# A change to a kernel

A Trainium2 kernel in raw Bass. Each change is traced through the code before it is run; then its result is given, and at the end why.

## The inputs

From the reference program:

~~~python
kernel_name = 'mk_decoder_preln_d2_seqx_r8_209ff1'
~~~

The reference program's inputs, by name, type and shape:

~~~text
x: float32 [64, 128, 128]
ctx_1024: float32 [64, 77, 128]
fside_BxSxS2_0: float32 [64, 128, 77]
mask_BxSxS2_ik1: int32 [64, 128, 77]
L0_attn_w_q: float32 [128, 128]
L0_attn_w_k: float32 [128, 128]
L0_attn_w_v: float32 [128, 128]
L0_attn_w_o: float32 [128, 128]
L0_xattn_wq_k: float32 [128, 128]
L0_xattn_wq_b: float32 [128]
L0_xattn_wk_k: float32 [128, 128]
L0_xattn_wk_b: float32 [128]
L0_xattn_wv_k: float32 [128, 128]
L0_xattn_wv_b: float32 [128]
L0_xattn_wo_k: float32 [128, 128]
L0_xattn_wo_b: float32 [128]
L0_ffn_gate_w: float32 [512, 128]
L0_ffn_up_w: float32 [512, 128]
L0_ffn_down_w: float32 [128, 512]
L0_ffn_s_in: float32 [1]
L0_ffn_s_in_down: float32 [1]
L1_attn_Wk: float32 [128, 128]
L1_attn_bk: float32 [128]
L1_attn_Wq: float32 [128, 128]
L1_attn_bq: float32 [128]
L1_attn_Wv: float32 [128, 128]
L1_attn_bv: float32 [128]
L1_attn_Wp: float32 [128, 128]
L1_attn_bp: float32 [128]
L1_xattn_qkv_w: float32 [384, 128]
L1_xattn_qkv_b: float32 [384]
L1_xattn_sa_out_w: float32 [128, 128]
L1_xattn_sa_out_b: float32 [128]
L1_xattn_in_proj_w: float32 [384, 128]
L1_xattn_in_proj_b: float32 [384]
L1_xattn_mha_out_w: float32 [128, 128]
L1_xattn_mha_out_b: float32 [128]
L1_xattn_lin1_w: float32 [512, 128]
L1_xattn_lin1_b: float32 [512]
L1_xattn_lin2_w: float32 [128, 512]
L1_xattn_lin2_b: float32 [128]
L1_xattn_ln1_g: float32 [128]
L1_xattn_ln1_b: float32 [128]
L1_xattn_ln2_g: float32 [128]
L1_xattn_ln2_b: float32 [128]
L1_xattn_ln3_g: float32 [128]
L1_xattn_ln3_b: float32 [128]
L1_ffn_router_w: float32 [128, 8]
L1_ffn_router_b: float32 [8]
L1_ffn_w_c_fc: float32 [8, 128, 512]
L1_ffn_b_c_fc: float32 [8, 1, 512]
L1_ffn_w_gate: float32 [8, 128, 512]
L1_ffn_b_gate: float32 [8, 1, 512]
L1_ffn_w_c_proj: float32 [8, 512, 128]
L1_ffn_b_c_proj: float32 [8, 1, 128]
~~~

## The kernel

This version passes the check below. Parts that the changes do not touch are left out, as marked.

~~~python
from contextlib import ExitStack, contextmanager
import numpy as np
import concourse.bass as bass
from concourse import mybir
ALU = mybir.AluOpType
ACT = mybir.ActivationFunctionType
F32 = mybir.dt.float32
BF16 = mybir.dt.bfloat16
F16 = mybir.dt.float16
I32 = mybir.dt.int32
U32 = mybir.dt.uint32
AX_X = mybir.AxisListType.X
N_EXPERT = 8
CAPACITY = 38
P = 128
C = 128
QUAD = 4
STREAMS = 2
PER_ITER = QUAD * STREAMS
STEP = 32
# ... lines 21 to 23 left out
NCTX = 77
# ... lines 25 to 35 left out
class Core:
    def __init__(self, nc, ctx, n_batch):
        self.nc, self.ctx, self.n_batch = nc, ctx, n_batch
        self.homes = {turn: [nc.alloc_semaphore(f"{turn}_{k}").num for k in range(n)]
                      for turn, n in (("even", N_EVEN), ("odd", N_ODD))}
        self.loop_end = (n_batch // PER_ITER - 1) * STEP + 2
    def sb(self, name, shape, dt=F32):
        return self.ctx.enter_context(self.nc.sbuf_tensor(name, shape, dt))
    @contextmanager
    def _from(self, address):
        before, self.nc.sbuf_base = self.nc.sbuf_base, address
        yield
        self.nc.sbuf_base = before
    def place(self, address):
        self.ctx.enter_context(self._from(address))
    def x_cols(self, i, s, b=0, n=1):
        return self.x[:, bass.ds((i - 1) * (PER_ITER * C // STEP) + (s * QUAD + b) * C, n * C)]
class Stage:
    def __init__(self, core, name, place, before):
        self.core, self.name, self.place, self.before = core, name, place, before
        self.nums = core.homes["odd" if place % 2 else "even"]
        self.every, self.from_one = [], []
    def sem(self, name, counted=False):
        sem = bass.SemaphoreHandle(f"{self.name}_{name}", self.nums[len(self.every)])
# ... lines 60 to 64 left out
        for sem in self.from_one:
# ... lines 66 to 71 left out
    def last(self, engine, name):
        engine.wait_ge(self.named[name], 1 + UNIT * (self.core.n_batch // QUAD))
# ... lines 74 to 80 left out
def sems(stage, names, plain=""):
    made = {n: stage.sem(n, counted=True) for n in names.split()}
    made.update({n: stage.sem(n) for n in plain.split()})
    stage.named = made
    return made
class Chain:
    def __init__(self, stage, name, per_iter=0):
        self.sem, self.per_iter, self.count, self.base = stage.sem(name), per_iter, 0, 0
# ... lines 89 to 94 left out
    def last(self, engine, ins):
        self.link(engine, ins, self.per_iter - self.count)
# ... lines 97 to 104 left out
class LayerNorm:
    def __init__(self, stage, prefix):
        core = self.core = stage.core
# ... lines 108 to 114 left out
    def statistics(self, dve, i, source):
        for s in range(STREAMS):
            for b in range(QUAD):
                ins = dve.bn_stats(self.stats[s][:, b, :], source(s, b))
        ins.then_inc(self.stats_done, STEP)
        dve.wait_ge(self.stats_done, i + STEP)
        dve.memset(self.spare[:], 0.0)
        for s in range(STREAMS):
            for b in range(QUAD):
                ins = dve.bn_aggr(self.mv[s][:, b, :], self.stats[s][:, b, :])
            ins.then_inc(self.mv_done, UNIT)
# ... lines 126 to 147 left out
    def rsqrt(self, pool, i, s):
        pool.wait_ge(self.mv_done, i + UNIT * (s + 1))
        pool.tensor_scalar(self.ve[s][:], self.mv[s][:, :, 1], LN_EPS, None, ALU.add).then_inc(self.ve_done, UNIT)
        pool.wait_ge(self.ve_done, i + UNIT * (s + 1))
        pool.tensor_tensor(self.rstd[s][:], self.ve[s][:], self.core.minus_half[:, 0:QUAD],
                           ALU.pow).then_inc(self.rstd_done, UNIT)
# ... lines 154 to 161 left out
def quad_cols(core, q, b=0, n=1):
# ... lines 163 to 188 left out
class QuadNorm:
    def __init__(self, stage, prefix):
        core = self.core = stage.core
# ... lines 192 to 198 left out
    def statistics(self, dve, q, source):
        for b in range(QUAD):
            ins = dve.bn_stats(self.stats[q.s][:, b, :], source(b))
        ins.then_inc(self.stats_done, UNIT)
        dve.wait_ge(self.stats_done, q.at + UNIT)
        dve.memset(self.spare[:], 0.0)
        for b in range(QUAD):
            ins = dve.bn_aggr(self.mv[q.s][:, b, :], self.stats[q.s][:, b, :])
        ins.then_inc(self.mv_done, UNIT)
    def rsqrt(self, pool, q):
        pool.wait_ge(self.mv_done, q.at + UNIT)
        pool.tensor_scalar(self.ve[q.s][:], self.mv[q.s][:, :, 1], LN_EPS, None, ALU.add).then_inc(self.ve_done, UNIT)
        pool.wait_ge(self.ve_done, q.at + UNIT)
        pool.tensor_tensor(self.rstd[q.s][:], self.ve[q.s][:], self.core.minus_half[:, 0:QUAD],
                           ALU.pow).then_inc(self.rstd_done, UNIT)
# ... lines 214 to 219 left out
def l0_attention(core, psum, before):
    nc = core.nc
    H, DH = 16, 8
# ... lines 223 to 232 left out
    stage = Stage(core, "a0", 1, before)
    sem = sems(stage, "xn xnT_ps xnT qk_ps v_ps v_evac qk_evac sq ss qk_n hi lo parts kqT_ps kqT s_ps "
                           "tanh p masked pvh_ps pv n_ps rden y yT_ps yT o_ps x_out", "zeros zeros1 ones")
    ln = QuadNorm(stage, "a0ln")
    xn = [core.sb(f"a0_xn{s}", [P, QUAD, C]) for s in range(2)]
# ... lines 238 to 244 left out
    DV = DH + 1
    VW = 32 + DV
# ... lines 247 to 256 left out
    K_BANK = (ODD, EVEN, ODD, EVEN)
# ... lines 258 to 264 left out
    def vector(dve):
        def statistics(q):
            if isinstance(q.at, int) and q.at == 1:
                dve.wait_ge(core.x_first, 16)
            if isinstance(q.at, int) and q.at == 1 + 2 * UNIT:
                dve.wait_ge(core.x_in, 16 * (core.n_batch // PER_ITER - 1))
            ln.statistics(dve, q, lambda b: quad_cols(core, q, b))
        def normalise(q, c):
            if c:
                dve.wait_ge(sem["xnT_ps"], c.at + UNIT)
            ln.apply(dve, q, lambda b: quad_cols(core, q, b), lambda b: xn[q.s][:, b, :], sem["xn"])
# ... lines 276 to 376 left out
        return dict(run=run)
# ... lines 378 to 409 left out
        return dict(run=run)
    def scalar(act):
# ... lines 412 to 422 left out
        def input_copy(q, c):
            act.wait_ge(sem["xnT_ps"], q.at + UNIT)
            if c:
                act.wait_ge(sem["v_ps"], c.at + UNIT)
            act.copy(xnT[q.s][:], psum[:, EVEN, :]).then_inc(sem["xnT"], UNIT)
# ... lines 428 to 475 left out
        return dict(run=run)
    def tensor(pe):
        def turn_input(q):
            pe.wait_ge(sem["xn"], q.at + UNIT)
            for b in range(QUAD):
                ins = pe.transpose(psum[:, EVEN, b * P:(b + 1) * P], xn[q.s][:, b, :], core.ident)
            ins.then_inc(sem["xnT_ps"], UNIT)
# ... lines 483 to 496 left out
        def keys(q, n):
            pe.wait_ge(sem["parts"], q.at + UNIT)
            bank = psum[:, K_BANK[n], :].bitcast(F16)
            for w in range(2):
                for g in range(JH):
                    at = (n * JH + g) * P
                    ins = pe.transpose(bank[:, (w * JH + g) * P:(w * JH + g + 1) * P],
                                       parts[1 - w][:].rearrange("p h c d -> p (h c d)")[:, at:at + P], core.ident_half[:])
            ins.then_inc(sem["kqT_ps"], UB)
# ... lines 506 to 626 left out
        return dict(run=run)
    stage.vector, stage.gpsimd, stage.scalar, stage.tensor = vector, gpsimd, scalar, tensor
    stage.x_out = sem["x_out"]
    return stage
def host_constants():
# ... lines 632 to 650 left out
    place, at, cols = {}, 0, []
    for name, a in parts.items():
        a = np.ascontiguousarray(a, dtype=np.float32)
        place[name] = (at, a.shape[1])
        at += a.shape[1]
        cols.append(a)
    return place, np.ascontiguousarray(np.concatenate(cols, axis=1))
# ... lines 658 to 677 left out
def prepare(core, psum, inp):
    nc = core.nc
    core.w, core.b = {}, {}
    place, n_const = core.const_place
# ... lines 682 to 685 left out
    core.ident, core.turn, core.until = tables["ident"], tables["turn"], tables["until"]
    core.cos_k, core.sin_k, core.cos_q, core.sin_q = (tables[n] for n in ("cos_k", "sin_k", "cos_q", "sin_q"))
    core.slot, core.expert = tables["slot"], tables["expert"]
    core.head_mask = {8: tables["mask8"], 16: tables["mask16"]}
    core.minus_half = core.sb("minus_half", [P, QUAD * 32])
    core.ident16 = core.sb("ident16", [P, P], BF16)
    core.ident_half = core.sb("ident_half", [P, P], F16)
    core.ones16 = core.sb("ones16", [P, P], BF16)
    core.one = core.sb("one", [P, 1])
    core.until16 = core.sb("until16", [P, P], BF16)
    core.ones = core.sb("ones", [P, P])
    core.far = core.sb("far", [P, P // 2], F16)
    core.bo_rows = core.sb("bo_rows", [P, C], BF16)
    core.kbias_cols = core.sb("kbias_cols", [P, 4])
    core.kbias2_cols = core.sb("kbias2_cols", [P, 2])
    core.bvo_rows = core.sb("bvo_rows", [P, C], BF16)
    core.lin1_bias = core.sb("lin1_bias", [P, 4])
# ... lines 703 to 706 left out
        core.w[name] = wT[:, at[0] * P:(at[-1] + 1) * P]
    for name in DIRECT:
        core.w[name] = core.sb(f"w_{name}", [P, C])
    core.w["router"] = core.sb("w_router", [P, N_EXPERT])
    for name in ("l1a_qJ", "l1a_kJ", "l1a_vp", "x_vo", "x_q"):
        core.w[name] = core.sb(f"w_{name}", [P, C])
# ... lines 713 to 715 left out
        core.b[name] = core.sb(f"b_{name}", [P, n])
    for name in ("l1a_bvp", "x_bvo", "x_plus2", "x_plus3"):
        core.b[name] = core.sb(f"b_{name}", [P, C])
    core.bias_col = core.sb("bias_col", [P, P])
    core.bias_at, at = {}, 0
    for name, _, n in BIAS_ROWS:
        core.bias_at[name] = at
        at += n
    n_rows = at
    core.rot_bias = core.sb("rot_bias", [P, 2])
    core.scaled_bias = core.sb("scaled_bias", [P, 2])
    core.wq16 = core.sb("wq16", [P, 12 * P], BF16)
    core.alpha = core.sb("alpha", [P, 3])
    core.free = nc.sbuf_base
    stage = Stage(core, "su", 0, None)
    sem = sems(stage, "", "q_in w_in small_in raw_in zero consts T_ps T_copied fold_ps max_ps diag max_bc ident16 "
                           "max scaled grid rowT_ps rowT wq_ready qT_ps bvb done bo bvo folded")
# ... lines 733 to 774 left out
    for name, r, n in BIAS_ROWS:
        flat = inp[name]
        if len(flat.shape) == 3:
            flat = flat.rearrange("e a f -> (e a f)")
        flat = flat.rearrange("(r c) -> r c", c=P)
# ... lines 780 to 965 left out
    stage.sync, stage.gpsimd, stage.scalar, stage.tensor, stage.vector, stage.over = sync, gpsimd, scalar, tensor, vector, over
    return stage
def l0_cross(core, psum, before, inp):
    nc = core.nc
    H, DH, J = 16, 8, 4
    W = J * NCTX
    VW = 32 + DH
# ... lines 973 to 975 left out
    stage = Stage(core, "x0", 2, before)
    sem = sems(stage, "xn xnT_ps xnT q_ps qT ctxT_ps ctxT kT_ps kexp v_ps v neg s_ps max sub exp sum rden gated "
                           "weighted pT_ps pT pv_ps yT o_ps x_out stats mean ve rstd shift",
               "ctx_in0 ctx_in1 gate_in0 gate_in1 mask_in0 mask_in1 blank")
    sb = lambda n, shape, dt=F32: core.sb(f"x0_{n}", shape, dt)
    pair = lambda n, shape, dt=F32: [sb(f"{n}{s}", shape, dt) for s in range(2)]
# ... lines 982 to 985 left out
    xn, xnT = sb("xn", [P, QUAD, C]), sb("xnT", [P, QUAD * P])
    qT, kexp = pair("qT", [P, QUAD * P]), pair("kexp", [P, QUAD, J, NCTX])
    cx, ctxT = pair("ctx", [NCTX, QUAD, C]), sb("ctxT", [P, QUAD * NCTX])
# ... lines 989 to 1016 left out
    def tensor(pe):
        def turn_input(q):
            pe.wait_ge(sem["xn"], q.at + UNIT)
            pe.wait_ge(sem["kexp"], q.at + UNIT)
            for b in range(QUAD):
                ins = pe.transpose(psum[:, MISC, b * P:(b + 1) * P], xn[:, b, :], core.ident)
            ins.then_inc(sem["xnT_ps"], UNIT)
# ... lines 1024 to 1033 left out
                pe.wait_ge(sem["qT"], h.at + UNIT)
# ... lines 1035 to 1037 left out
        def keys(q):
            pe.wait_ge(sem["ctxT"], q.at + UNIT)
            pe.matmul(psum[:, MISC, 0:QUAD * NCTX], core.w["l0x_k"][:], ctxT[:], start=True,
                      stop=True).then_inc(sem["kT_ps"], UNIT)
# ... lines 1042 to 1049 left out
                pe.wait_ge(sem["qT"], q.at + UNIT)
                pe.wait_ge(sem["kexp"], q.at + UNIT)
# ... lines 1052 to 1149 left out
        return dict(run=run)
    def scalar(act):
# ... lines 1152 to 1155 left out
            act.copy(ctxT[:], psum[:, MISC, 0:QUAD * NCTX]).then_inc(sem["ctxT"], UNIT)
# ... lines 1157 to 1164 left out
            ins.then_inc(sem["kexp"], UNIT // 2)
        def input_copy(q, c):
            act.wait_ge(sem["xnT_ps"], q.at + UNIT)
            if c:
                act.wait_ge(sem["q_ps"], c.at + UNIT)
            act.copy(xnT[:], psum[:, MISC, :]).then_inc(sem["xnT"], UNIT)
# ... lines 1171 to 1175 left out
                           scale=float(DH) ** -0.5).then_inc(sem["qT"], UNIT)
        def normalise(q, two):
            if two[0] == 0:
                act.wait_ge(sem["shift"], q.at + UNIT)
                act.wait_ge(sem["xnT_ps"], q.at)
            for b in two:
                ins = act.activation(xn[:, b, :], quad_cols(core, q, b), ACT.Identity, bias=shift[q.s][:, b:b + 1],
                                     scale=rstd[q.s][:, b:b + 1])
            ins.then_inc(sem["xn"], UNIT // 2)
# ... lines 1185 to 1240 left out
        return dict(run=run)
    def gpsimd(pool):
# ... lines 1243 to 1255 left out
        def roots(q, before):
# ... lines 1257 to 1260 left out
                pool.wait_ge(sem["xn"], before.at + UNIT)
# ... lines 1262 to 1280 left out
        return dict(run=run)
    def vector(dve):
        def statistics(q, c):
# ... lines 1284 to 1368 left out
        return dict(run=run)
    stage.sync, stage.tensor, stage.scalar, stage.gpsimd, stage.vector = sync, tensor, scalar, gpsimd, vector
    stage.x_out = sem["x_out"]
    return stage
def l0_ffn(core, psum, before, inp):
# ... lines 1374 to 1382 left out
    stage = Stage(core, "f0", 3, before)
    sem = sems(stage, "stats mean ve rstd shift xn xmax x_inv xa xabs xsum xqn xclip xq xqT_ps xqT gate_ps up_ps silu "
                           "h0 h1 h2 h3 hmax0 hmax1 h_inv ha0 ha1 habs hsum hqn0 hqn1 hclip hq0 hq1 hqT_ps0 hqT_ps1 hqT "
                           "down_ps0 down_ps1 down_ps2 down_ps3 x_out", "gs")
# ... lines 1387 to 1391 left out
    xn = core.sb("f0_xn", [P, QUAD * C])
# ... lines 1393 to 1421 left out
    def tensor(pe):
        def turn_input(q):
            pe.wait_ge(sem["xq"], q.at + UNIT)
            for b in range(QUAD):
                ins = pe.transpose(turned(0)[:, b * P:(b + 1) * P], xq[:, b * C:(b + 1) * C], core.ident16[:])
            ins.then_inc(sem["xqT_ps"], UNIT)
# ... lines 1428 to 1500 left out
    def scalar(act):
        def normalise(q, k):
            act.wait_ge(sem["shift"], q.at + UNIT)
            if k == 0:
                act.wait_ge(sem["xmax"], q.at)
                act.wait_ge(sem["xa"], q.at)
            for b in (2 * k, 2 * k + 1):
                ins = act.activation(xn[:, b * C:(b + 1) * C], quad_cols(core, q, b), ACT.Identity,
                                     bias=shift[q.s][:, b:b + 1], scale=rstd[q.s][:, b:b + 1])
            ins.then_inc(sem["xn"], UNIT // 2)
# ... lines 1511 to 1514 left out
        def input_copy(q):
            act.wait_ge(sem["xqT_ps"], q.at + UNIT)
            act.wait_ge(sem["gate_ps"], q.at)
            act.wait_ge(sem["up_ps"], q.at)
            act.copy(xqT[:], turned(0)).then_inc(sem["xqT"], UNIT)
# ... lines 1520 to 1562 left out
    def gpsimd(pool):
        def roots(q):
# ... lines 1565 to 1623 left out
    def vector(dve):
        def statistics(q):
            for b in range(QUAD):
                ins = dve.bn_stats(stats[q.s][:, b, :], quad_cols(core, q, b))
            ins.then_inc(sem["stats"], UNIT)
            dve.wait_ge(sem["stats"], q.at + UNIT)
            dve.memset(spare[:], 0.0)
            for b in range(QUAD):
                ins = dve.bn_aggr(mv[q.s][:, b, :], stats[q.s][:, b, :])
            ins.then_inc(sem["mean"], UNIT)
# ... lines 1634 to 1744 left out
def l1_attention(core, psum, before):
# ... lines 1746 to 1751 left out
    pair = lambda n, shape, dt=F32: [sb(f"{n}{s}", shape, dt) for s in range(2)]
# ... lines 1753 to 1755 left out
    xn, xnT = sb("xn", [P, QUAD, C]), pair("xnT", [P, QUAD * P])
    kT, qT = pair("kT", [P, QUAD, P]), pair("qT", [P, QUAD, P])
# ... lines 1758 to 1766 left out
    def tensor(pe):
        def turn_input(q):
            pe.wait_ge(sem["xn_lo"], q.at + UNIT)
            pe.wait_ge(sem["xn_hi"], q.at + UNIT)
            pe.wait_ge(sem["xnT"], q.at)
            for b in range(QUAD):
                ins = pe.transpose(psum[:, IN_BANK, b * P:(b + 1) * P], xn[:, b, :], core.ident)
            ins.then_inc(sem["xnT_ps"], UNIT)
# ... lines 1775 to 1820 left out
    def scalar(act):
# ... lines 1822 to 1825 left out
        def input_copy(q, c):
            act.wait_ge(sem["xnT_ps"], q.at + UNIT)
            if c:
                act.wait_ge(sem["vp_ps"], c.at + UNIT)
            act.copy(xnT[q.s][:], psum[:, IN_BANK, :]).then_inc(sem["xnT"], UNIT)
# ... lines 1831 to 1863 left out
    def gpsimd(pool):
        def roots(q):
# ... lines 1866 to 1900 left out
    def vector(dve):
        def statistics(q, h):
# ... lines 1903 to 1973 left out
def l1_cross(core, psum, before, inp):
    nc = core.nc
    H, DH, J, U = 8, 16, 2, 2
    W = J * NCTX
    VW = 32 + DH
# ... lines 1979 to 1983 left out
    stage = Stage(core, "x1", 5, before)
    sem = sems(stage, "ctxT_ps ctxT kT_ps kexp v_ps v tT_ps tT u1_ps z1T_ps z1T q_ps qT s_ps max sub exp sum rden "
                           "weighted pT_ps pT pv_ps yT u2_ps u2 z2T_ps z2T l1_ps hT u3_ps u3 plus2 plus3 gained2 gained3 "
                           "gained x_plus x_out stats0 stats1 stats2 stats3 mean0 mean1 mean2 mean3 ve0 ve1 ve2 ve3 "
# ... lines 1988 to 2004 stand in the diff
    yT = sb("yT", [P, QUAD * P])
# ... lines 2006 to 2011 left out
    flat = lambda ap: ap.rearrange("p b c -> p (b c)")
# ... lines 2013 to 2020 left out
    def tensor(pe):
# ... lines 2022 to 2031 left out
        def keys(q):
            pe.wait_ge(sem["ctxT"], q.at + UNIT)
            pe.matmul(psum[:, KEY_BANK, 0:QUAD * NCTX], core.w["in_kT"], ctxT[:], start=True,
                      stop=True).then_inc(sem["kT_ps"], UNIT)
        def values_in(q):
            pe.wait_ge(sem["ctxT"], q.at + UNIT)
# ... lines 2038 to 2041 left out
        def turn_input(q):
            turn(q, INPUT_BANK, z[0], sem["z0"], sem["tT_ps"])
# ... lines 2044 to 2106 left out
        def run(after):
            stage.enter(pe)
            def segment(c, h, p, l):
                if h:
                    if p:
                        pe.wait_ge(sem["u2"], p.at + UNIT)
                    elif c:
                        pe.wait_ge(sem["qT"], c.at + UNIT)
                    diagonal_attention(h)
                if l:
# ... lines 2117 to 2119 left out
                    else:
                        pe.wait_ge(sem["ctxT"], h.at + UNIT)
                    turn_context(l)
                if p:
                    if h:
                        pe.wait_ge(sem["kexp"], h.at + UNIT)
# ... lines 2126 to 2131 stand in the diff
                if p:
                    if c:
# ... lines 2134 to 2137 left out
                if c:
                    if p:
                        pe.wait_ge(sem["z2T"], p.at + UNIT)
                    else:
                        pe.wait_ge(sem["kexp"], h.at + UNIT)
                    turn_weights(c, 0, 0)
                    if l:
                        pe.wait_ge(sem["ctxT"], l.at + UNIT)
# ... lines 2146 to 2156 left out
                    hidden(p, 2)
                    hidden(p, 3)
# ... lines 2159 to 2164 stand in the diff
                    else:
                        pe.wait_ge(sem["yT"], p.at + UNIT)
# ... lines 2167 to 2172 left out
                    pe.wait_ge(sem["pT"], c.at + 8)
                    turn_weights(c, 1, 1)
# ... lines 2175 to 2180 stand in the diff
                    pe.wait_ge(sem["pT"], c.at + 12)
                    turn_weights(c, 1, 3)
                if h:
                    if p:
                        pe.wait_ge(sem["hT"], p.at + UNIT)
                    elif c:
# ... lines 2187 to 2193 left out
                if l:
                    if c:
                        pe.wait_ge(sem["pT"], c.at + 14)
                    else:
                        pe.wait_ge(sem["kexp"], h.at + UNIT)
                    keys(l)
                if c:
                    if h:
# ... lines 2202 to 2208 stand in the diff
                if p:
                    if c:
                        pe.wait_ge(sem["pT"], c.at + UNIT)
# ... lines 2212 to 2217 stand in the diff
                    else:
                        pe.wait_ge(sem["v"], h.at + UNIT)
# ... lines 2220 to 2225 stand in the diff
            turn_input(first)
            segments(pe, N_QUADS, segment)
        return dict(run=run)
    def scalar(act):
        def evacuate(q, dst, bank, ready, used, done):
            act.wait_ge(ready, q.at + UNIT)
            act.wait_ge(used, q.at)
            act.copy(dst[:], psum[:, bank, :]).then_inc(done, UNIT)
        def context_copy(q):
# ... lines 2235 to 2237 left out
            act.copy(ctxT[:], psum[:, CTX_BANK, 0:QUAD * NCTX]).then_inc(sem["ctxT"], UNIT)
        def keys_copy(q, j, before):
# ... lines 2240 to 2242 left out
            act.activation(kexp[q.s][:, :, j, :], psum[:, KEY_BANK, 0:QUAD * NCTX].rearrange("p (b m) -> p b m", m=NCTX),
                           ACT.Identity, bias=core.kbias2_cols[:, j:j + 1],
                           scale=core.head_mask[DH][:, j:j + 1]).then_inc(sem["kexp"], UU)
        def input_copy(q):
            evacuate(q, zT[0], INPUT_BANK, sem["tT_ps"], sem["u1_ps"], sem["tT"])
        def first_copy(q):
            evacuate(q, zT[1], FIRST_BANK, sem["z1T_ps"], sem["q_ps"], sem["z1T"])
        def queries_copy(q, before):
# ... lines 2251 to 2253 left out
            act.activation(qT[q.s][:], psum[:, QUERY_BANK, :], ACT.Identity, bias=core.scaled_bias[:, 1:2],
                           scale=float(DH) ** -0.5).then_inc(sem["qT"], UNIT)
        def normalise(q, k, half, source):
            if half == 0:
                act.wait_ge(sem[f"shift{k}"], q.at + UNIT)
                act.wait_ge(sem[("tT_ps", "z1T_ps", "z2T_ps")[k]], q.at)
                if k:
                    act.wait_ge(sem[f"plus{k + 1}"], q.at)
            for b in (2 * half, 2 * half + 1):
                ins = act.activation(z[k][:, b, :], source(b), ACT.Identity, bias=shift[k][q.s][:, b:b + 1],
                                     scale=rstd[k][q.s][:, b:b + 1])
            ins.then_inc(sem[f"z{k}"], UNIT // 2)
# ... lines 2266 to 2274 left out
        def turned(q, n, c):
            act.wait_ge(sem["pT_ps"], q.at + UU * n + UC * (c + 1))
            act.wait_ge(sem["pv_ps"], q.at)
            act.copy(pT[0:NCTX, n, c, :], psum[0:NCTX, TURN_BANKS[c % 2], :]).then_inc(sem["pT"], UC)
        def outputs_copy(q):
            evacuate(q, yT, OUT_BANK, sem["pv_ps"], sem["u2_ps"], sem["yT"])
        def second_copy(q):
            evacuate(q, zT[2], SECOND_BANK, sem["z2T_ps"], sem["l1_ps"], sem["z2T"])
# ... lines 2283 to 2287 left out
        def run(after):
            stage.enter(act)
            def segment(c, h, p, l):
# ... lines 2291 to 2297 left out
                if h:
# ... lines 2299 to 2301 left out
                    input_copy(h)
# ... lines 2303 to 2306 left out
                if c:
# ... lines 2308 to 2313 stand in the diff
                    turned(c, 0, 0)
# ... lines 2315 to 2323 left out
                if c:
# ... lines 2325 to 2330 stand in the diff
                if c:
# ... lines 2332 to 2341 left out
    def gpsimd(pool):
        def roots(q, k):
# ... lines 2344 to 2354 left out
        def first_residual(q, before):
            pool.wait_ge(sem["z1"], q.at + UNIT)
            if before:
                pool.wait_ge(sem["u2"], before.at + UNIT)
# ... lines 2359 to 2375 left out
        def add_bias(q):
            pool.wait_ge(sem["z0"], q.at + UNIT)
            x = quad_cols(core, q, 0, QUAD).rearrange("p (b c) -> p b c", c=C)
            pool.tensor_tensor(x, x, bc(core.b["ln3_b"][:], 1, QUAD), ALU.add).then_inc(sem["x_plus"], UNIT)
        def run(after):
            stage.enter(pool)
            def segment(c, h, p, l):
# ... lines 2383 to 2386 left out
                if c:
                    roots(c, 2)
                    add_bias(c)
                if h:
# ... lines 2391 to 2396 stand in the diff
                    weights(h, 1)
# ... lines 2398 to 2407 left out
    def vector(dve):
        def statistics(q, k, source):
            for b in range(QUAD):
                ins = dve.bn_stats(stats[k][q.s][:, b, :], source(b))
            ins.then_inc(sem[f"stats{k}"], UNIT)
            dve.wait_ge(sem[f"stats{k}"], q.at + UNIT)
            dve.memset(spare[:], 0.0)
            for b in range(QUAD):
                ins = dve.bn_aggr(mv[k][q.s][:, b, :], stats[k][q.s][:, b, :])
            ins.then_inc(sem[f"mean{k}"], UNIT)
# ... lines 2418 to 2422 left out
        def second_sum(q):
# ... lines 2424 to 2426 left out
            dve.tensor_tensor(flat(u2[:]), psum[:, CROSS_BANK, :], flat(plus2[q.s][:]), ALU.add).then_inc(sem["u2"], UNIT)
        def second_statistics(q):
            dve.wait_ge(sem["u2"], q.at + UNIT)
            statistics(q, 2, lambda b: u2[:, b, :])
        def third_sum(q):
            dve.wait_ge(sem["u3_ps"], q.at + UNIT)
            dve.wait_ge(sem["plus3"], q.at + UNIT)
            dve.tensor_tensor(flat(u3[:]), psum[:, FEED_BANK, :], flat(plus3[:]), ALU.add).then_inc(sem["u3"], UNIT)
# ... lines 2435 to 2470 left out
        def residual(q):
# ... lines 2472 to 2474 left out
            dve.tensor_tensor(x, x, flat(w3[:]), ALU.add).then_inc(sem["x_out"], UNIT)
        def run(after):
            stage.enter(dve)
            def segment(c, h, p, l):
                if l:
                    input_statistics(l)
# ... lines 2481 to 2489 stand in the diff
                    reciprocals(h, 0)
                if p:
                    third_sum(p)
                if h:
# ... lines 2494 to 2499 stand in the diff
                    denominators(h, 1)
# ... lines 2501 to 2509 stand in the diff
            first = Quad(1, 0)
# ... lines 2511 to 2516 left out
        return dict(run=run)
# ... lines 2518 to 2524 stand in the diff
    SLOTS = E * K
    CHUNK = 3 * K
    NCH = -(-SLOTS // CHUNK)
    PAD = NCH * CHUNK - SLOTS
    N = PER_ITER
# ... lines 2530 to 2535 stand in the diff
    xn = core.sb("m_xn", [P, N, C])
    xnT = core.sb("m_xnT", [P, N * P])
    logit = core.sb("m_logit", [P, N, E])
# ... lines 2539 to 2542 left out
    prod = core.sb("m_prod", [P, 2, N, E])
# ... lines 2544 to 2547 left out
    over = core.sb("m_over", [P, 2, N])
# ... lines 2549 to 2557 stand in the diff
    o_all = core.sb("m_oT", [P, N * SLOTS + PAD])
    oT = o_all[:, 0:N * SLOTS].rearrange("p (b e s) -> p b e s", b=N, e=E)
# ... lines 2560 to 2571 left out
    def tensor(pe):
        def turn_input(i, s):
            if s == 1:
                pe.wait_ge(sem["xnT"], i + UNIT)
            for b in range(QUAD):
                n = s * QUAD + b
                pe.wait_ge(sem["xn"], i + BATCH * (n + 1))
                ins = pe.transpose(psum[:, 1, b * P:(b + 1) * P], xn[:, n, :], core.ident)
            ins.then_inc(sem["xnT_ps"], UNIT)
        def router(i):
            pe.wait_ge(sem["xnT"], i + STEP)
            for n in range(N):
# ... lines 2584 to 2601 stand in the diff
                e, f = k // NF, k % NF
                rhs = xt[:, e, :, :].rearrange("p b s -> p (b s)")
                before = k - 1 if k >= 2 else 0
                pe.wait_ge(sem["h"], i + before)
                pe.matmul(psum[:, 2 + k % 2, 0:N * K], core.w_fc[:, e, f * P:(f + 1) * P], rhs,
# ... lines 2607 to 2625 left out
            pe.wait_ge(sem["xt"], i + STEP)
# ... lines 2627 to 2646 left out
            pe.wait_ge(sem["used"], i + (2 * STEP if ahead else STEP))
# ... lines 2648 to 2655 left out
            for n in range(N):
# ... lines 2657 to 2663 left out
                for j in range(NCH):
                    rows = min(CHUNK, SLOTS - j * CHUNK)
# ... lines 2666 to 2668 left out
                if ahead and n + 2 < N:
                    dispatch(i + STEP, n + 2)
# ... lines 2671 to 2686 stand in the diff
            act.copy(xnT[:, s * QUAD * P:(s + 1) * QUAD * P], psum[:, 1, :]).then_inc(sem["xnT"], UNIT)
# ... lines 2688 to 2696 stand in the diff
                act.wait_ge(sem["h_ps"], i + k + 1)
                if k >= 2:
                    act.wait_ge(sem["z"], i + k - 1)
                act.activation(hb[:, k % 2, :], psum[:, 2 + k % 2, 0:N * K], ACT.Identity,
# ... lines 2701 to 2710 left out
            def combine_copy(n):
                act.wait_ge(sem["ct_ps"], i + BATCH * (n + 1))
                act.copy(ct[:, n, :], psum[0:CHUNK, 0, 0:NCH * P]).then_inc(sem["ct"], BATCH)
# ... lines 2714 to 2729 left out
            def rows_copy(n):
# ... lines 2731 to 2733 left out
                act.copy(orow[:, n % 2, :], psum[0:CHUNK, 6 + n % 2, 0:NCH * P]).then_inc(sem["orow"], BATCH)
            if ahead:
                slots_copy(i + STEP, 1)
            rows_copy(0)
            for n in range(N):
                if n + 1 < N:
                    rows_copy(n + 1)
                if ahead and n + 2 < N:
# ... lines 2742 to 2764 stand in the diff
            ln.statistics_of(dve, i, s, lambda b: core.x_cols(i, s, b))
        def normalise(i, s):
            ln.apply(dve, i, s, lambda b: core.x_cols(i, s, b), lambda b: xn[:, s * QUAD + b, :], sem["xn"])
        def best(i):
            chain.start(i)
            dve.wait_ge(sem["logit_ps"], i + STEP)
            dve.tensor_tensor(logit[:], psum[:, 1, 0:N * E].rearrange("p (b e) -> p b e", b=N),
                              bc(core.b["router_b"][:], 1, N), ALU.add).then_inc(sem["logit"], STEP)
            dve.wait_ge(sem["logit"], i + STEP)
# ... lines 2774 to 2779 left out
        def choose(i):
            for n in range(N):
                ins = dve.max_index(idx[:, n, :], top[:, n, :], logit[:, n, :])
            ins.then_inc(sem["idx"], STEP)
            dve.wait_ge(sem["idx"], i + STEP)
            link(dve.tensor_copy(idxf[:], idx[:, :, 0:2].rearrange("p b k -> p k b")))
            for k in range(2):
                ins = dve.tensor_tensor(oh[:, k, :, :], bc(idxf[:, k, :], 2, E), bc(core.expert, 1, N), ALU.is_equal)
                ins.then_inc(sem["oh"], UNIT)
        def probabilities(i):
            prob_chain.start(i)
            dve.wait_ge(sem["eexp"], i + STEP)
# ... lines 2792 to 2801 stand in the diff
            link(dve.tensor_scalar(pos[:], pos[:], -1.0, None, ALU.add))
            link(dve.tensor_scalar(idxf[:], idxf[:], float(K), None, ALU.mult))
        def keys(i):
            link(dve.tensor_scalar(over[:], pos[:], float(K), -4.0 * P * E, ALU.is_ge, ALU.mult))
            link(dve.tensor_tensor(key[:], idxf[:], pos[:], ALU.add))
            link(dve.tensor_tensor(key[:], key[:], over[:], ALU.add))
            ins = dve.scalar_tensor_tensor(out=back[:], in0=pos[:], scalar=float(K - 1), in1=idxf[:], op0=ALU.min, op1=ALU.add)
            chain.last(dve, ins)
        def slots(i, n):
            if n >= 2:
                dve.wait_ge(sem["xt_ps"], i + BATCH * (n - 1))
            d = disp[:, n % 2, :]
            dve.tensor_scalar(d, core.slot, key[:, 0, n:n + 1], None, ALU.is_equal).then_inc(sem["c1"], BATCH)
            dve.wait_ge(sem["c1"], i + BATCH * (n + 1))
            dve.scalar_tensor_tensor(out=d, in0=core.slot, scalar=key[:, 1, n:n + 1], in1=d, op0=ALU.is_equal,
                                     op1=ALU.add).then_inc(sem["disp"], BATCH)
        def iteration(i, ahead):
# ... lines 2819 to 2854 left out
            for s in range(STREAMS):
                if ahead:
                    for n in ((0, 1, 2, 3, 4, 5), (6, 7))[s]:
                        slots(i + STEP, n)
                dve.wait_ge(sem["y_ps"], i + UNIT * (s + 1))
                x = core.x_cols(i, s, 0, QUAD)
# ... lines 2861 to 2880 stand in the diff
    with ExitStack() as ctx:
        core = Core(nc, ctx, n_batch)
        core.const_place = const_place
        psum = ctx.enter_context(nc.psum_tensor("psum", [P, 8, 512], F32))
# ... lines 2885 to 2889 left out
        core.opened = nc.alloc_semaphore("opened")
        prep = prepare(core, psum, inp)
        free = core.free
# ... lines 2893 to 2900 left out
        free = nc.sbuf_base
        f0 = l0_ffn(core, psum, x0, inp)
        core.place(free)
# ... lines 2904 to 2911 stand in the diff
            a0.begin(pe)
            prep.tensor(pe)
            parts = [stage.tensor(pe) for stage in (a0, x0, f0, a1, x1, m)]
            for part, after in zip(parts, parts[1:] + [None]):
                part["run"](after)
# ... lines 2917 to 2947 left out
def kernel(**inputs):
# ... lines 2949 to 2951 left out
    place, const = host_constants()
# ... lines 2953 to 2962 left out
~~~

## The check

Each version is built for the chip and then run in the instruction-level simulator with its race detector on. The run must end, and the outputs must be finite and agree with the reference within bounds. A version can fail by a data race, a semaphore race, a deadlock, NaN or inf, wrong values, a read of memory that it has not written, or a refusal by the build. The simulator fills memory that was never written with NaN and refuses most reads of bytes that still belong to an earlier tile.

## Change 1, to the kernel above

~~~diff
--- before.py
+++ after.py
@@ -1988,17 +1988,19 @@
                            "rstd0 rstd1 rstd2 rstd3 shift0 shift1 shift2 z0 z1 z2 z3", "ctx_in0 ctx_in1 blank")
     sb = lambda n, shape, dt=F32: core.sb(f"x1_{n}", shape, dt)
     pair = lambda n, shape, dt=F32: [sb(f"{n}{s}", shape, dt) for s in range(2)]
+    cx, ctxT, kexp = pair("ctx", [NCTX, QUAD, C]), sb("ctxT", [P, QUAD * NCTX]), pair("kexp", [P, QUAD, J, NCTX])
+    qT = pair("qT", [P, QUAD * P])
+    z0, zT0, zT1 = sb("z0", [P, QUAD, C]), sb("zT0", [P, QUAD * P]), sb("zT1", [P, QUAD * P])
+    stage.early_end = nc.sbuf_base
     stats = [pair(f"stats{k}_", [P, QUAD, 6]) for k in range(4)]
     mv = [pair(f"mv{k}_", [P, QUAD, 2]) for k in range(4)]
     ve, rstd, lower, shift = ([pair(f"{n}{k}_", [P, QUAD]) for k in range(4)] for n in ("ve", "rstd", "lower", "shift"))
     spare = sb("spare", [P, 1])
-    z = [sb(f"z{k}", [P, QUAD, C]) for k in range(4)]
-    zT = [sb(f"zT{k}", [P, QUAD * P]) for k in range(3)]
+    z = [z0] + [sb(f"z{k}", [P, QUAD, C]) for k in range(1, 4)]
+    zT = [zT0, zT1, sb("zT2", [P, QUAD * P])]
     u2, u3, w3 = (sb(n, [P, QUAD, C]) for n in ("u2", "u3", "w3"))
     plus2, plus3 = pair("plus2_", [P, QUAD, C]), sb("plus3", [P, QUAD, C])
-    cx, ctxT, kexp = pair("ctx", [NCTX, QUAD, C]), sb("ctxT", [P, QUAD * NCTX]), pair("kexp", [P, QUAD, J, NCTX])
     v = pair("v", [P, QUAD * H, VW])
-    qT = pair("qT", [P, QUAD * P])
     score = sb("score", [P, U, 2 * H * NCTX])
     mx, den, rden = (sb(n, [P, U, 2 * H]) for n in ("mx", "den", "rden"))
     pT = sb("pT", [P, U, CHUNKS, 4 * P])
@@ -2126,6 +2128,12 @@
                     else:
                         pe.wait_ge(sem["pT"], p.at + 14)
                     turn_second(p)
+                if c and not h:
+                    pe.wait_ge(core.opened, 6)
+                    after["input"](0)
+                elif p and not c:
+                    after["dispatch"](0)
+                    after["dispatch"](1)
                 if h:
                     pe.wait_ge(sem["tT"], h.at + UNIT)
                     values_in(h)
@@ -2159,6 +2167,11 @@
                 if h:
                     pe.wait_ge(sem["z1"], h.at + UNIT)
                     turn_first(h)
+                elif c:
+                    after["input"](1)
+                else:
+                    after["dispatch"](2)
+                    after["dispatch"](3)
                 if c:
                     if h:
                         pe.wait_ge(sem["v"], h.at + UNIT)
@@ -2175,6 +2188,8 @@
                 if h:
                     pe.wait_ge(sem["z1T"], h.at + UNIT)
                     queries(h)
+                elif c:
+                    after["router"]()
                 if c:
                     pe.wait_ge(sem["pT"], c.at + 10)
                     turn_weights(c, 1, 2)
@@ -2202,7 +2217,10 @@
                         pe.wait_ge(sem["qT"], h.at + UNIT)
                     else:
                         pe.wait_ge(sem["u2"], p.at + UNIT)
+                        after["logits_read"]()
                     project(c)
+                    if not h:
+                        after["places"]()
                 if h:
                     pe.wait_ge(sem["sub"], h.at + 8)
                     scores(h, 1)
@@ -2212,6 +2230,9 @@
                     else:
                         pe.wait_ge(sem["u3"], p.at)
                     feed(p, 0)
+                    if not c:
+                        after["dispatch"](4)
+                        after["dispatch"](5)
                 if l:
                     if c:
                         pe.wait_ge(sem["yT"], c.at + UNIT)
@@ -2220,6 +2241,9 @@
                     turn_input(l)
                 if p:
                     feed(p, 1)
+                    if not c:
+                        after["dispatch"](6)
+                        after["dispatch"](7)
             first = Quad(1, 0)
             turn_context(first)
             keys(first)
@@ -2308,6 +2332,12 @@
                     exp(c, 1)
                 if l:
                     context_copy(l)
+                elif c and not h:
+                    act.wait_ge(core.opened, 6)
+                    after["input"](0)
+                elif not c:
+                    after["slots"](0)
+                    after["slots"](1)
                 if p:
                     hidden_copy(p, 0)
                 if c:
@@ -2325,6 +2355,8 @@
                     turned(c, 0, 3)
                 if h:
                     first_copy(h)
+                elif c:
+                    after["input"](1)
                 if p:
                     hidden_copy(p, 2)
                     hidden_copy(p, 3)
@@ -2391,6 +2423,10 @@
                     weights(h, 0)
                 if l:
                     roots(l, 1)
+                elif h:
+                    pool.wait_ge(core.opened, 6)
+                    after["roots"](0)
+                    after["roots"](1)
                 if p:
                     roots(p, 3)
                 if h:
@@ -2481,9 +2517,17 @@
                 if h:
                     maximum(h, 0)
                     subtract(h, 0, c)
+                if c and not h:
+                    after["choose"]()
                 if c:
                     second_sum(c)
                     second_statistics(c)
+                if c and not h:
+                    after["keys"]()
+                    after["slots"](0)
+                    after["slots"](1)
+                elif not c and not h:
+                    after["slots"](4)
                 if h:
                     denominators(h, 0)
                     maximum(h, 1)
@@ -2494,6 +2538,10 @@
                     subtract(h, 1, c)
                 if l:
                     first_statistics(l)
+                elif h:
+                    dve.wait_ge(core.opened, 6)
+                    after["statistics"](0)
+                    after["statistics"](1)
                 if p:
                     third_statistics(p)
                 if h:
@@ -2501,9 +2549,21 @@
                     reciprocals(h, 1)
                 if l:
                     values_copy(l, c)
+                elif h:
+                    after["normalise"](0)
+                    after["normalise"](1)
+                elif c:
+                    after["slots"](2)
+                else:
+                    after["slots"](5)
+                    after["slots"](6)
                 if p:
                     normalise_third(p, 0)
                     normalise_third(p, 1)
+                    if c and not h:
+                        after["slots"](3)
+                    elif not c:
+                        after["slots"](7)
                     residual(p)
             dve.memset(v[0][:], 0.0).then_inc(sem["blank"], 1)
             dve.wait_ge(sem["blank"], 1)
@@ -2518,7 +2578,7 @@
     stage.sync, stage.tensor, stage.scalar, stage.gpsimd, stage.vector = sync, tensor, scalar, gpsimd, vector
     stage.x_out = sem["x_out"]
     return stage
-def moe(core, psum, before, inp, out):
+def moe(core, psum, before, inp, out, early, late):
     nc = core.nc
     E, K, F = N_EXPERT, CAPACITY, 512
     NF = F // P
@@ -2530,6 +2590,7 @@
     stage = Stage(core, "m", 6, before)
     sem = sems(stage, "xn xnT_ps xnT logit_ps logit top idx oh diff eexp prob count_ps used pos key "
                           "disp xt_ps xt h_ps h g_ps z act o_ps oT comb ct_ps ct or_ps orow y_ps x_out c1 c2", "stored padded")
+    core.place(early)
     ln = LayerNorm(stage, "mln")
     chain = Chain(stage, "chain", STEP)
     prob_chain = Chain(stage, "prob_chain", STEP)
@@ -2549,9 +2610,11 @@
     key = core.sb("m_key", [P, 2, N])
     back = core.sb("m_back", [P, 2, N])
     disp = core.sb("m_disp", [P, 2, SLOTS])
+    xt = core.sb("m_xt", [P, E, N, K])
+    assert nc.sbuf_base <= late
+    core.place(late)
     comb = core.sb("m_comb", [P, 2, SLOTS + PAD])
     comb2 = core.sb("m_comb2", [P, SLOTS])
-    xt = core.sb("m_xt", [P, E, N, K])
     hb = core.sb("m_hb", [P, 2, N * K])
     z = core.sb("m_z", [P, 2, N * K])
     hid = core.sb("m_hid", [P, 4, N * K])
@@ -2584,18 +2647,18 @@
                 ins = pe.matmul(psum[:, 1, n * E:(n + 1) * E], xnT[:, n * P:(n + 1) * P], core.w["router"][:],
                                 start=True, stop=True)
             ins.then_inc(sem["logit_ps"], STEP)
-        def places(i):
+        def places(i, bank=1):
             pe.wait_ge(sem["oh"], i + STEP)
             pe.wait_ge(sem["logit"], i + STEP)
             flat = [oh[:, k, :, :].rearrange("p b e -> p (b e)") for k in range(2)]
-            pe.matmul(psum[:, 1, 0:N * E], core.until16[:], flat[0], start=True, stop=True)
-            pe.matmul(psum[:, 1, N * E:2 * N * E], core.ones16[:], flat[0], start=True, stop=False)
-            pe.matmul(psum[:, 1, N * E:2 * N * E], core.until16[:], flat[1], start=False,
+            pe.matmul(psum[:, bank, 0:N * E], core.until16[:], flat[0], start=True, stop=True)
+            pe.matmul(psum[:, bank, N * E:2 * N * E], core.ones16[:], flat[0], start=True, stop=False)
+            pe.matmul(psum[:, bank, N * E:2 * N * E], core.until16[:], flat[1], start=False,
                       stop=True).then_inc(sem["count_ps"], STEP)
-        def dispatch(i, n):
+        def dispatch(i, n, bank=2):
             pe.wait_ge(sem["disp"], i + BATCH * (n + 1))
             pe.wait_ge(sem["h"] if n < 2 else sem["xt"], i + (0 if n < 2 else BATCH * (n - 1)))
-            pe.matmul(psum[:, 2 + n % 2, 0:SLOTS], xn[:, n, :], disp[:, n % 2, :], start=True,
+            pe.matmul(psum[:, bank + n % 2, 0:SLOTS], xn[:, n, :], disp[:, n % 2, :], start=True,
                       stop=True).then_inc(sem["xt_ps"], BATCH)
         def iteration(i, ahead):
             def hidden(k):
@@ -2671,16 +2734,17 @@
         def run(after):
             stage.enter(pe)
             pe.wait_ge(sem["padded"], 1)
-            turn_input(1, 0)
-            turn_input(1, 1)
-            router(1)
-            places(1)
-            for n in range(N):
-                dispatch(1, n)
             with pe.Fori(1, core.loop_end - STEP, STEP) as i:
                 iteration(i, True)
             iteration(core.loop_end - 1, False)
-        return dict(run=run)
+        def lead_dispatch(n):
+            if n == 0:
+                pe.wait_ge(sem["used"], 1 + STEP)
+            if n == 1:
+                before.last(pe, "u2")
+            dispatch(1, n, 0)
+        return dict(run=run, input=lambda s: turn_input(1, s), router=lambda: router(1), places=lambda: places(1, 0),
+                    logits_read=lambda: pe.wait_ge(sem["logit"], 1 + STEP), dispatch=lead_dispatch)
     def scalar(act):
         def input_copy(i, s):
             act.wait_ge(sem["xnT_ps"], i + UNIT * (s + 1))
@@ -2688,9 +2752,9 @@
         def chosen_exp(i):
             act.wait_ge(sem["diff"], i + STEP)
             act.activation(ex[:], diff[:], ACT.Exp).then_inc(sem["eexp"], STEP)
-        def slots_copy(i, n):
+        def slots_copy(i, n, bank=2):
             act.wait_ge(sem["xt_ps"], i + BATCH * (n + 1))
-            act.copy(xt[:, :, n, :], psum[:, 2 + n % 2, 0:SLOTS].rearrange("p (e s) -> p e s", e=E)
+            act.copy(xt[:, :, n, :], psum[:, bank + n % 2, 0:SLOTS].rearrange("p (e s) -> p e s", e=E)
                      ).then_inc(sem["xt"], BATCH)
         def iteration(i, ahead):
             def first(k):
@@ -2742,23 +2806,21 @@
                     slots_copy(i + STEP, n + 2)
         def run(after):
             stage.enter(act)
-            input_copy(1, 0)
-            input_copy(1, 1)
-            for n in range(N):
-                slots_copy(1, n)
+            for n in range(2, N):
+                slots_copy(1, n, 0)
             with act.Fori(1, core.loop_end - STEP, STEP) as i:
                 iteration(i, True)
             iteration(core.loop_end - 1, False)
-        return dict(run=run)
+        return dict(run=run, input=lambda s: input_copy(1, s), slots=lambda n: slots_copy(1, n, 0))
     def gpsimd(pool):
         def run(after):
             stage.enter(pool)
             pool.memset(comb[:, :, SLOTS:], 0.0)
             pool.memset(o_all[:, N * SLOTS:], 0.0).then_inc(sem["padded"], 1)
-            with pool.Fori(1, core.loop_end, STEP) as i:
+            with pool.Fori(1 + STEP, core.loop_end, STEP) as i:
                 for s in range(STREAMS):
                     ln.rsqrt(pool, i, s)
-        return dict(run=run)
+        return dict(run=run, roots=lambda s: ln.rsqrt(pool, 1, s))
     def vector(dve):
         link = lambda ins: chain.link(dve, ins)
         def statistics(i, s):
@@ -2792,10 +2854,10 @@
             prob_chain.link(dve, dve.tensor_scalar(diff[:], ex[:], 1.0, None, ALU.add))
             prob_chain.link(dve, dve.reciprocal(prob[:, 0, :], diff[:]))
             prob_chain.last(dve, dve.tensor_tensor(prob[:, 1, :], ex[:], prob[:, 0, :], ALU.mult))
-        def finish(i):
+        def finish(i, bank=1):
             dve.wait_ge(sem["count_ps"], i + STEP)
             dve.wait_ge(sem["oh"], i + STEP)
-            dve.tensor_tensor(prod[:].rearrange("p k b e -> p (k b e)"), psum[:, 1, 0:2 * N * E],
+            dve.tensor_tensor(prod[:].rearrange("p k b e -> p (k b e)"), psum[:, bank, 0:2 * N * E],
                               oh[:].rearrange("p k b e -> p (k b e)"), ALU.mult).then_inc(sem["used"], STEP)
             dve.wait_ge(sem["used"], i + STEP)
             link(dve.tensor_reduce(pos[:], prod[:], AX_X, ALU.add))
@@ -2861,20 +2923,17 @@
                 dve.tensor_tensor(x, x, psum[:, 1, :], ALU.add).then_inc(sem["x_out"], UNIT)
         def run(after):
             stage.enter(dve)
-            for s in range(STREAMS):
-                statistics(1, s)
-            for s in range(STREAMS):
-                normalise(1, s)
-            best(1)
-            choose(1)
-            finish(1)
-            keys(1)
-            for n in range(N):
-                slots(1, n)
             with dve.Fori(1, core.loop_end - STEP, STEP) as i:
                 iteration(i, True)
             iteration(core.loop_end - 1, False)
-        return dict(run=run)
+        def lead_choose():
+            best(1)
+            choose(1)
+        def lead_keys():
+            finish(1, 0)
+            keys(1)
+        return dict(run=run, statistics=lambda s: statistics(1, s), normalise=lambda s: normalise(1, s),
+                    choose=lead_choose, keys=lead_keys, slots=lambda n: slots(1, n))
     stage.sync, stage.tensor, stage.scalar, stage.gpsimd, stage.vector = sync, tensor, scalar, gpsimd, vector
     return stage
 def decoder(nc, inp, out, n_batch, const_place):
@@ -2904,8 +2963,7 @@
         a1 = l1_attention(core, psum, f0)
         core.place(free)
         x1 = l1_cross(core, psum, a1, inp)
-        core.place(free)
-        m = moe(core, psum, x1, inp, out)
+        m = moe(core, psum, x1, inp, out, free, x1.early_end)
         block = ctx.enter_context(nc.Block())
         @block.tensor
         def _(pe):
~~~

### Trace

1. Diff, in order.
 - x1 buffers: `cx, ctxT, kexp, qT, z0, zT0, zT1` move to the front; `stage.early_end = nc.sbuf_base` follows them.
 - x1 tensor: the tail segments call `after["input"]`, `router`, `logits_read`, `places`, `dispatch` (PSUM banks 1, then 0 and 1).
 - x1 scalar: `after["input"]` and `after["slots"](0)`, `(1)`.
 - x1 gpsimd: `after["roots"]`, behind `core.opened` at 6.
 - x1 vector: `statistics`, `normalise`, `choose`, `keys`, `slots` are spread over the tail.
 - moe signature: gains `early, late`. `core.place(early)` comes before `LayerNorm`; `xt` moves before `comb`; then `assert nc.sbuf_base <= late` and `core.place(late)`.
 - moe engines: the preludes go; `places`, `dispatch`, `slots_copy` and `finish` take a bank; the pool loop starts at `1 + STEP`.
 - decoder: `core.place(free)` before moe goes; the call passes `free, x1.early_end`.

2. The new x1 order, in bytes per partition. `core.sb` has `dt=F32`, and the x1 `sb` lambda has the same default, so each element is 4 bytes. QUAD = 4, C = P = 128, NCTX = 77, J = 2.
 - ctx: 4·128·4 = 2048, a pair is 4096.
 - ctxT: 4·77·4 = 1232.
 - kexp: 4·2·77·4 = 2464, a pair is 4928.
 - qT: 4·128·4 = 2048, a pair is 4096.
 - z0, zT0, zT1: 3·2048 = 6144.
 Sum: 4096 + 1232 + 4928 + 4096 + 6144 = 20496. x1 is built right after `core.place(free)`, so `early_end` is `free` + 20496 plus any alignment padding. The partition count of ctx is 77, but a tensor reserves its bytes on all partitions, so 2048 stands.

3. Does the moe early group fit in that? `core.place(early)` sets `nc.sbuf_base` to `free`, the same value. E = 8, K = 38, N = PER_ITER = 8, SLOTS = 304. Buffers printed between the place and the assert, all with the default F32:
 - m_xn [P, 8, 128]: 4096.
 - m_xnT [P, 1024]: 4096.
 - m_logit [P, 8, 8]: 256.
 - m_prod [P, 2, 8, 8]: 512.
 - m_over, m_key, m_back [P, 2, 8]: 64 each, 192.
 - m_disp [P, 2, 304]: 2432.
 - m_xt [P, 8, 8, 38]: 2432 elements, 9728.
 Sum: 4096 + 4096 = 8192; + 256 = 8448; + 512 = 8960; + 192 = 9152; + 2432 = 11584; + 9728 = 21312. The LayerNorm buffers and `top`, `idx`, `idxf`, `oh`, `diff`, `ex`, `prob`, `pos`, whose allocations are left out, can only add to this.

4. So the cursor at the assert is at least `free` + 21312, against `late` = `free` + 20496, over by at least 816 bytes. Could padding reverse this? With 32-byte rounding only ctxT grows, 1232 to 1248, giving 20512. With 64-byte rounding: ctxT 1280, kexp 2496 twice, giving 20608. With 128-byte rounding: ctxT 1280, kexp 2560 twice, giving 20736. The moe side never falls below 21312, as rounding only raises it. The inequality holds in each case.

5. Could `late` be measured from a different start? The decoder lines read `core.place(free)`, `x1 = l1_cross(...)`, `m = moe(..., free, x1.early_end)`, with nothing between and `free` not rebound. Lines 1979 to 1983 of `l1_cross` are left out; the helper `sb` is made only after the stage, and an allocation there is not shown. `Stage` and `sems` make semaphore handles on the printed lines. The assert therefore evaluates false on the printed lines.

6. Might the unmoved code make m_xt narrower? Its declaration is in the diff, `core.sb("m_xt", [P, E, N, K])`, with no dtype argument; the same holds for `m_disp`. `m_xn` and `m_xnT` are printed without one too. The four largest alone give 20352, and m_logit lifts that to 20608, already above 20496.

7. Remaining places, briefly: the reuse itself. Would m_xn overwrite live ctx data? In the segment with h and no l, `after["normalise"]` writes xn near the bottom of the region, after the norm buffers, where ctx sits. The last quad's context was transposed one segment earlier, and DVE reaches this point after `subtract(h, 1, c)`, which needs scores from kexp, itself made from ctxT. The scores follow `wait_ge(sem["kexp"], ...)`, so ctx of h has been read.

8. Does xnT meet kexp or ctxT? With xn starting a few hundred bytes up, xnT begins near 4.3 to 4.6 KB and ends near 8.7 KB, across ctxT and kexp[0]. It is written by `after["input"](0)` and `(1)` on ACT in the segment with c and no h. `values_in(h)`, which uses ctxT, was issued in the segment before. Scores of c completed before `exp(c, 1)`, which ACT runs just above. That closes the kexp read.

9. PSUM: `places(1, 0)` writes bank 0, and dispatch uses banks 0 and 1 through `bank + n % 2`. For n = 0 the wait is `used` at 1 + STEP, after `finish` has read bank 0; for n = 1 it is `before.last(pe, "u2")`. The x1 bank constants are left out, so the other users of those banks cannot be settled from these lines.

10. Pool: `roots` covers i = 1 and the loop starts at 1 + STEP, so the trips are neither doubled nor missed. The `padded` memsets still precede the PE wait in `run`. The added DVE calls run in the order statistics, normalise, choose, keys, slots 0 to 7, which matches the old prelude.

11. Weighing. The size failure is met while Python is still building `moe`, before any instruction is simulated, and does not depend on a schedule: at least 21312 bytes asked of a 20496-byte window. The possible PSUM or reuse hazards come later and would not be reached. The build is expected to stop at `assert nc.sbuf_base <= late`. The remaining doubt is a hidden allocation in x1 before `sb`.

Verdict before the run: the build refuses it (chance of passing: 6 in 100).

### Result

The version was refused by the build.

~~~text
AssertionError: 
  line 3018, in kernel: decoder(nc, aps, out, shape[0], (place, const.shape[1]))
  line 2966, in decoder: m = moe(core, psum, x1, inp, out, free, x1.early_end)
  line 2614, in moe: assert nc.sbuf_base <= late
~~~

## Trying a fix

Steps 3 and 4 found it: line 2614, `assert nc.sbuf_base <= late`, compares their 21312 plus hidden buffers with 20496. The window needs more x1 buffers dead before `xt` is written; `z1` and `yT`, finished by `u2`, supply 4096 bytes behind `zT1`, where only `xt` lands.

~~~diff
--- before.py
+++ after.py
@@ -1992,4 +1992,5 @@
     qT = pair("qT", [P, QUAD * P])
     z0, zT0, zT1 = sb("z0", [P, QUAD, C]), sb("zT0", [P, QUAD * P]), sb("zT1", [P, QUAD * P])
+    z1, yT = sb("z1", [P, QUAD, C]), sb("yT", [P, QUAD * P])
     stage.early_end = nc.sbuf_base
     stats = [pair(f"stats{k}_", [P, QUAD, 6]) for k in range(4)]
@@ -1997,5 +1998,5 @@
     ve, rstd, lower, shift = ([pair(f"{n}{k}_", [P, QUAD]) for k in range(4)] for n in ("ve", "rstd", "lower", "shift"))
     spare = sb("spare", [P, 1])
-    z = [z0] + [sb(f"z{k}", [P, QUAD, C]) for k in range(1, 4)]
+    z = [z0, z1] + [sb(f"z{k}", [P, QUAD, C]) for k in range(2, 4)]
     zT = [zT0, zT1, sb("zT2", [P, QUAD * P])]
     u2, u3, w3 = (sb(n, [P, QUAD, C]) for n in ("u2", "u3", "w3"))
@@ -2005,5 +2006,4 @@
     mx, den, rden = (sb(n, [P, U, 2 * H]) for n in ("mx", "den", "rden"))
     pT = sb("pT", [P, U, CHUNKS, 4 * P])
-    yT = sb("yT", [P, QUAD * P])
     hT = sb("hT", [P, NF, QUAD * P])
     CTX_BANK, KEY_BANK, VALUE_BANK, INPUT_BANK, SELF_BANK, FIRST_BANK = 3, 2, 0, 0, 1, 1
~~~

The window becomes 24592 bytes, leaving 3280 above the printed 21312 for the norm and routing buffers, which likely need about 1600. `xt` is first copied after `dispatch(0)`, behind `project(c)` and DVE's `second_sum(c)`, so `yT` and `z1` are likely free. The late group may start some 1700 bytes higher, a modest risk for the SBUF total. Bank use in the new lead, hidden by the assert, is the larger doubt, yet a pass is likelier. Chance of passing: 80 in 100.

The patched version deadlocked.

~~~text
DeadlockException: Deadlock detected!
simulate(): machine quiescent with 5 timeline(s) still parked — deadlock:
  Core 0: PE waits for ACT, ACT waits for DVE, DVE waits for PE.
  The program has branches, so an instruction said to be still to come may never run.
  Core 0: PE is stuck at I-4970 (EventSemaphore, just before kernel.py:2661): m_xt (Sem117) is 9 and must be >= 13. ACT I-11374 (TensorCopy, kernel.py:2757) would add 4, but comes 2 instructions after I-11372, where ACT is stuck; 13 more instructions would add to it.
  Core 0: ACT is stuck at I-11372 (EventSemaphore, just before kernel.py:2757): x1_x_out (Sem186) is 241 and must be >= 257. DVE I-8563 (TensorTensor, kernel.py:2511) would add 16, but comes 29 instructions after I-8530, where DVE is stuck.
[cut]
~~~

### A second try, on top of the first

The run shows the size fault is gone and a deadlock it hid. PE at `dispatch(4)` needs `m_xt` at 1 + 4·3 = 13 and sees 9. ACT copies only slots 0 and 1 in the tail; slot 2 is copied after `stage.enter(act)`, which needs `x1_x_out` at 257. The missing 16 come from `residual(p)`, and DVE, before it, likely waits in `third_sum(p)` for `feed(p, 1)`, behind `dispatch(4)`. Change 1 set this off with `range(2, N)` copies behind the enter. The same slip stands at `dispatch(5)`: it needs slot 3, and `after["slots"](5)` follows `third_sum(p)` on DVE. A repair can copy slots 2 and 3 on ACT in the tail and put `dispatch(5)` behind `feed(p, 1)`; this keeps the early lead.

~~~diff
--- before.py
+++ after.py
@@ -2233,5 +2233,4 @@
                     if not c:
                         after["dispatch"](4)
-                        after["dispatch"](5)
                 if l:
                     if c:
@@ -2243,4 +2242,5 @@
                     feed(p, 1)
                     if not c:
+                        after["dispatch"](5)
                         after["dispatch"](6)
                         after["dispatch"](7)
@@ -2361,4 +2361,7 @@
                     hidden_copy(p, 2)
                     hidden_copy(p, 3)
+                    if not c:
+                        after["slots"](2)
+                        after["slots"](3)
                 if c:
                     turned(c, 1, 0)
@@ -2807,5 +2810,5 @@
         def run(after):
             stage.enter(act)
-            for n in range(2, N):
+            for n in range(4, N):
                 slots_copy(1, n, 0)
             with act.Fori(1, core.loop_end - STEP, STEP) as i:
~~~

PE issued `dispatch(2)` and `dispatch(3)` before it stuck, so ACT's two new copies can finish and free `dispatch(4)` and `dispatch(5)`. DVE then gets 21 and 25 in `xt_ps` for slots 6 and 7 and reaches `residual(p)`; ACT enters and copies slots 4 to 7 for `dispatch(6)` and `dispatch(7)`. Each slot is still copied once. Unseen bank users and the main loop after the lead remain a risk, but a pass is likelier. Chance of passing: 78 in 100.

The patched version passed the check.

The run confirms that the patched version fits its window and ends. It was not run on a chip. The patch cures both faults. That DVE waited in `third_sum(p)`, and that `z1` and `yT` are free after `u2`, were guesses at left-out lines. The move of `dispatch(5)` was not tested alone. The patch puts `dispatch(5)` behind `feed(p, 1)`. Slots 4 to 7 are still copied after `stage.enter(act)`; of these `dispatch(6)` waits only for slot 4 and `dispatch(7)` for slots 4 and 5, and both stand behind `feed(p, 1)`.

## Why change 1 failed

Two rules decide. A group placed inside another stage's window must end before that window ends, and the change's own assert compares the two cursors while `moe` is being built. Before the change no such bound existed: `moe` began at `free` and wrote its buffers only after its engines had entered the stage.

The second rule shows once the window is large enough. Work moved in front of a stage's end may not wait for work that another engine does only after that end, if the end itself needs something that comes after the moved work. `dispatch(4)` stood ahead of `feed(p, 1)`, and `dispatch(5)` has to finish before DVE's `slots(7)` and so before `residual(p)`; neither can wait for a copy behind the enter. `dispatch(6)` and `dispatch(7)` may, because nothing that ends x1 waits for them. `dispatch` with n of 2 or more waits for slots up to n - 2 on ACT, while the change left those copies from slot 2 on behind `stage.enter(act)`, which waits for x1's last `x_out`. In the old prelude PE, ACT and DVE had all entered before the first `dispatch`, so the copies could follow it freely.

On a chip. The build refuses this version, so no program exists and nothing reaches a chip.

The trace in hindsight. The forecast was right, by the right cause. Steps 2 to 4 decided it, and their sums and padding cases hold; step 6 is correct too. Step 8 is incomplete in "across ctxT and kexp[0]": kexp[0] begins at 4096 + 1232 = 5328 and ends at 7792, so a buffer ending near 8.7 KB also enters kexp[1]. Step 1 is false in "the preludes go" for ACT: `for n in range(2, N)` with `slots_copy(1, n, 0)` stays in its `run`, after `stage.enter(act)`. That line carries the second fault, a deadlock, which the trace did not find: steps 9 and 10 check the banks and the order on Pool and DVE, but not whether ACT's copies can come in time for PE. Step 7 is incomplete: with m_xn starting a few hundred bytes up, its end passes 4096 and also lies over ctxT. The result settles step 5's doubt about the left-out x1 lines: nothing there widened the window enough. The refused build could not test the reuse of steps 7 and 8 or the banks of step 9; the patched version passed the check with both in place.

To carry over. When a change places an early group of buffers inside a window bounded by another stage's `early_end`, add up both sides in bytes from the shared start. A lower bound from the printed shapes may already exceed the window. Then follow each wait moved ahead of a stage's end to the work it awaits, and check that this work does not itself need anything that the waiting engine does only after the wait, be it through the stage's end or, as with `slots(5)` behind `third_sum(p)`, within the tail.
